# A change to a kernel

A Trainium2 kernel in raw Bass. Each change is traced through the code before it is run; then its result is given, and at the end why.

## The inputs

The reference program's inputs, by name, type and shape:

~~~text
x: float32 [6250, 96]
src: int32 [200000]
dst: int32 [200000]
edge_attr_96: float32 [200000, 96]
L0_gnn_W: float32 [96, 96]
L0_gnn_att_src: float32 [96]
L0_gnn_att_dst: float32 [96]
L0_gnn_bias: float32 [96]
L1_gnn_W_pre: float32 [96, 96]
L1_gnn_b_pre: float32 [96]
L1_gnn_W1: float32 [96, 96]
L1_gnn_b1: float32 [96]
L1_gnn_W2: float32 [96, 96]
L1_gnn_b2: float32 [96]
~~~

## The kernel

This version passes the check below.

~~~python
from contextlib import ExitStack
import concourse.bass as bass
from concourse import mybir
FP32 = mybir.dt.float32
INT32 = mybir.dt.int32
ALU = mybir.AluOpType
ACT = mybir.ActivationFunctionType
AX = mybir.AxisListType
P = 128
TILES = 8
SLOTS = 5
RING = 3
WIN = 72
FAR = 2.0 ** 50
NEG = -1e30
SLOPE = 0.2
EPS = 1e-5
CB = 4
def gnn(nc, x, src, dst, edge_attr, w0, att_src, att_dst, bias0, w_pre, b_pre, w1, b1, w2, b2, out):
    N, D = x.shape
    E = src.shape[0]
    GE = P * TILES
    GROUPS = -(-E // GE)
    ROUNDS = (GROUPS - 1) // SLOTS
    LAST = GROUPS - 1
    LAST_P = (E - LAST * GE) // TILES
    assert LAST == ROUNDS * SLOTS and LAST_P * TILES == E - LAST * GE
    D1 = D + 1
    D2 = D + 2
    CN = CB * P
    CHUNKS = -(-N // CN)
    LAST_N = N - (CHUNKS - 1) * CN
    assert LAST_N <= P and CHUNKS % RING == 1
    FULL = N // P
    NP = CHUNKS * CN
    assert NP >= N + WIN
    TG = GROUPS // 2
    assert GROUPS == 2 * TG and TG <= P
    MAXW = -(-(N - 1) // WIN)
    BITS = N.bit_length()
    ctx = ExitStack()
    with ctx:
        def sb(name, shape, dt=FP32):
            return ctx.enter_context(nc.sbuf_tensor(name, shape, dt))
        def sem(name):
            return ctx.enter_context(nc.semaphore(name))
        def sems(name, n):
            return [sem(f"{name}{i}") for i in range(n)]
        table0 = nc.dram_tensor("table0", (N, D2), FP32, kind="Internal").ap()
        table1 = nc.dram_tensor("table1", (N, D), FP32, kind="Internal").ap()
        iota = sb("iota", [P, NP], mybir.dt.int16)
        adst = sb("adst", [P, NP])
        peak = sb("peak", [P, NP])
        acc = sb("acc", [D1, NP])
        x1 = sb("x1", [P, NP // P, D])
        src_i = sb("src_i", [P, SLOTS, TILES], INT32)
        dst_i = sb("dst_i", [P, SLOTS, TILES], INT32)
        rows = sb("rows", [P, SLOTS, TILES * D2])
        attr = sb("attr", [P, SLOTS, TILES * D])
        onehot = sb("onehot", [P, SLOTS, TILES * WIN])
        other = sb("other", [P, TILES * WIN])
        score = sb("score", [P, TILES * WIN])
        top = sb("top", [P, WIN])
        top_col = sb("top_col", [WIN, 1])
        top_diag = sb("top_diag", [WIN, WIN])
        cand = sb("cand", [P, WIN])
        newp = sb("newp", [P, WIN])
        drop = sb("drop", [D1, WIN])
        fade = sb("fade", [D1, SLOTS, WIN])
        fade_x = sb("fade_x", [D1, WIN])
        onehot_x = sb("onehot_x", [P, TILES * WIN])
        no_node = sb("no_node", [P, TILES], INT32)
        far_dst = sb("far_dst", [P, SLOTS, TILES])
        ident = sb("ident", [P, P])
        ones = sb("ones", [P, P])
        zeros = sb("zeros", [P, P])
        w0x = sb("w0x", [D1, D2])
        w0t = sb("w0t", [D, D])
        att = sb("att", [D, 2])
        w0att = sb("w0att", [D, 2])
        w0dst = sb("w0dst", [D, P])
        w0both = sb("w0both", [D, P])
        turn_b = sb("turn_b", [D1, D1])
        w_prex = sb("w_prex", [D1, D])
        w1s = sb("w1s", [D, D])
        w2s = sb("w2s", [D, D])
        b1s = sb("b1s", [D, 1])
        b2s = sb("b2s", [D, 1])
        xs = sb("xs", [P, RING, CB * D])
        colw = sb("colw", [D1, RING, CN])
        colv = sb("colv", [D1, RING, CN])
        zcol = sb("zcol", [P, RING, CN])
        rowt = sb("rowt", [P, RING, CB * D2])
        rowu = sb("rowu", [P, RING, CB * D])
        den = sb("den", [P, RING, CB])
        rden = sb("rden", [P, RING, CB])
        bst = sb("bst", [P, CB, 6])
        mv = sb("mv", [P, RING, 2 * CB])
        var = sb("var", [P, RING, CB])
        rstd = sb("rstd", [P, RING, CB])
        newton = sb("newton", [P, CB])
        dsts = attr[0:TG, :, :].rearrange("p s n -> p (s n)")[:, 0:2 * GE].bitcast(INT32)\
            .rearrange("p (k e) -> p k e", k=2)
        low = sb("low", [TG, 2])
        high = sb("high", [TG, 2])
        steps_i = sb("steps_i", [TG, MAXW], INT32)
        more = sb("more", [TG, 2, MAXW])
        extra = sb("extra", [TG, 2])
        line = sb("line", [1, 2, GROUPS])
        upto = sb("upto", [1, GROUPS])
        run = sb("run", [1, GROUPS])
        win_tab = sb("win_tab", [1, 3, GROUPS], INT32)
        flat = onehot[0:1, :, :].rearrange("p s n -> p (s n)")
        flat_n = (CHUNKS - 1) * GROUPS
        begun = flat[:, 0:flat_n].rearrange("p (c g) -> p c g", g=GROUPS)
        ready = flat[:, flat_n:flat_n + (ROUNDS + 1) * (CHUNKS - 1)].rearrange("p (r c) -> p r c", c=CHUNKS - 1)
        since = sb("since", [1, CHUNKS - 1])
        ready_n = sb("ready_n", [1, ROUNDS + 1])
        due_tab = sb("due_tab", [1, 2, ROUNDS + 1], INT32)
        bank = [ctx.enter_context(nc.psum_tensor(f"bank{i}", [P, 512], FP32)) for i in range(8)]
        s_xa = sem("s_xa")
        s_xb = sem("s_xb")
        s_w0 = sem("s_w0")
        s_w = sem("s_w")
        s_turn = sem("s_turn")
        s_bias = sem("s_bias")
        s_dsts = sem("s_dsts")
        s_const = sem("s_const")
        s_fill = sem("s_fill")
        s_prep = sem("s_prep")
        s_prepc = sem("s_prepc")
        s_line = sem("s_line")
        s_tab0 = sem("s_tab0")
        s_tab = sem("s_tab")
        s_mark = sem("s_mark")
        s_v = sem("s_v")
        a_x = sem("a_x")
        a_t = sem("a_t")
        a_tc = sem("a_tc")
        a_row = sem("a_row")
        a_rowc = sem("a_rowc")
        a_keep = sem("a_keep")
        a_st = sems("a_st", RING)
        a_free = sem("a_free")
        a_h = sem("a_h")
        a_hc = sem("a_hc")
        a_col = sem("a_col")
        a_colc = sem("a_colc")
        a_peak = sem("a_peak")
        m_col = sem("m_col")
        m_t = sem("m_t")
        m_rden = sem("m_rden")
        m_th = sem("m_th")
        m_var = sem("m_var")
        m_dev = sem("m_dev")
        m_x1 = sem("m_x1")
        m_x1t = sem("m_x1t")
        m_colw = sem("m_colw")
        m_kc = sem("m_kc")
        m_kept = sem("m_kept")
        m_h = sem("m_h")
        m_g = sem("m_g")
        m_st = sem("m_st")
        m_v = sem("m_v")
        f_go = sem("f_go")
        f_y1 = sem("f_y1")
        f_g1 = sem("f_g1")
        f_y2 = sem("f_y2")
        f_g2 = sem("f_g2")
        f_s = sem("f_s")
        f_t = sem("f_t")
        f_var = sem("f_var")
        f_dev = sem("f_dev")
        f_o = sem("f_o")
        f_st = sem("f_st")
        f_v = sem("f_v")
        class Edge:
            def __init__(self, n):
                self.src = sems(f"e{n}_src", SLOTS)
                self.dst = sems(f"e{n}_dst", SLOTS)
                self.attr = sems(f"e{n}_attr", SLOTS)
                self.rows = sems(f"e{n}_rows", SLOTS)
                self.go = sem(f"e{n}_go")
                self.free = sem(f"e{n}_free")
                self.pad = sem(f"e{n}_pad")
                self.acc = sem(f"e{n}_acc")
                self.v = sem(f"e{n}_v")
        class Top:
            def __init__(self, n):
                self.top = sem(f"{n}_top")
                self.topt = sem(f"{n}_topt")
                self.away = sem(f"{n}_away")
                self.diag = sem(f"{n}_diag")
                self.topb = sem(f"{n}_topb")
                self.score = sem(f"{n}_score")
                self.w = sem(f"{n}_w")
        e0, e1 = Edge(0), Edge(1)
        t0, tx = Top("t0"), Top("tx")
        x0_acc, x1_acc = sem("x0_acc"), sem("x1_acc")
        x0_v, x1_v = sem("x0_v"), sem("x1_v")
        e0_far = sem("e0_far")
        e1_hot, e1_msg, x1_hot = sem("e1_hot"), sem("e1_msg"), sem("x1_hot")
        p_top, px_top = bank[0][0:WIN, 0:P], bank[3][0:WIN, 0:P]
        p_topb, px_topb = bank[1][:, 0:WIN], bank[4][:, 0:WIN]
        p_acc0, px_acc0 = bank[2][0:D1, 0:WIN], bank[5][0:D1, 0:WIN]
        p_node, p_node2 = bank[6], bank[7]
        p_acc1, px_acc1 = [bank[i][0:D, 0:WIN] for i in range(SLOTS)], bank[5][0:D, 0:WIN]
        assert SLOTS <= 5
        def by_tile(t):
            return t.rearrange("p (j n) -> p j n", j=TILES)
        def rows0(u):
            return rows[:, u, :].rearrange("p (j d) -> p j d", j=TILES)
        def rows1(u):
            return rows[:, u, 0:TILES * D].rearrange("p (j d) -> p j d", j=TILES)
        def over_tiles(t):
            return t[:, None, :].broadcast_to([P, TILES, WIN])
        def over_window(t):
            return t[:, :, None].broadcast_to([P, TILES, WIN])
        def by_block(t, w=D):
            return t[:, 0:CB * w].rearrange("p (b d) -> p b d", d=w)
        def columns(c):
            return bass.ds(c * CN, CN)
        def groups(eng, body, after_round=None):
            with eng.Fori(0, ROUNDS) as it:
                for u in range(SLOTS):
                    body(it * SLOTS + u, it, u)
                if after_round:
                    after_round(it)
            return body(LAST, ROUNDS, 0)
        chunk_regs = {}
        def due(eng, k, body):
            n = eng.value_load(due_tab[0:1, 0, bass.ds(k, 1)], min_val=0, max_val=CHUNKS - 1)
            with eng.If(n > 0):
                first = eng.value_load(due_tab[0:1, 1, bass.ds(k, 1)], min_val=0, max_val=CHUNKS - 2)
                if eng not in chunk_regs:
                    chunk_regs[eng] = eng.alloc_register("chunk")
                chunk_reg = chunk_regs[eng]
                eng.reg_mov(chunk_reg, first)
                with eng.Fori(0, n):
                    body(eng.snap(chunk_reg, min_val=0, max_val=CHUNKS - 2))
                    eng.reg_add(chunk_reg, chunk_reg, 1)
        def rest(eng, body):
            due(eng, ROUNDS, body)
            body(CHUNKS - 1, 1)
        def nodes(c, blocks):
            return bass.ds(c * CN, blocks * P)
        def chunks(eng, *stages, enter=None):
            most = max(lead for lead, _ in stages)
            rounds = (CHUNKS - most) // RING
            def peeled(t):
                for lead, body in stages:
                    if 0 <= t + lead < CHUNKS:
                        body(t + lead, (t + lead) % RING)
            for t in range(-most, 0):
                peeled(t)
            if enter:
                enter()
            with eng.Fori(0, rounds) as it:
                for u in range(RING):
                    for lead, body in stages:
                        body(it * RING + (u + lead), (u + lead) % RING)
            for t in range(rounds * RING, CHUNKS):
                peeled(t)
        class Steps:
            def __init__(self, eng, s, base, most):
                self.eng, self.s, self.base, self.n, self.most = eng, s, base, 0, most
            def step(self, ins):
                self.n += 1
                assert self.n <= self.most
                ins.then_inc(self.s, 1)
            def wait(self, n=None):
                self.eng.wait_ge(self.s, self.base + (n or self.n))
            def link(self, ins):
                self.step(ins)
                self.wait()
            def done(self):
                assert self.n == self.most
        block = ctx.enter_context(nc.Block())
        @block.sync
        def _(sp):
            part = 2 * CB
            sp.dma_start(w0x[0:D, 0:D], w0).then_inc(s_w0, 16)
            sp.dma_start(att[:, 0:1], att_src.rearrange("(d a) -> d a", a=1)).then_inc(s_w0, 16)
            sp.dma_start(att[:, 1:2], att_dst.rearrange("(d a) -> d a", a=1)).then_inc(s_w0, 16)
            sp.dma_start(x1[:, 0:part, :], x[0:part * P, :].rearrange("(b p) d -> p b d", p=P)).then_inc(s_xa, 16)
            sp.wait_ge(s_fill, 1)
            sp.dma_start(x1[:, part:FULL, :], x[part * P:FULL * P, :].rearrange("(b p) d -> p b d", p=P))\
                .then_inc(s_xb, 16)
            sp.dma_start(x1[0:N - FULL * P, FULL, :], x[FULL * P:N, :]).then_inc(s_xb, 16)
            sp.dma_start(w_prex[0:D, :], w_pre).then_inc(s_w, 16)
            sp.dma_start(w_prex[D:D1, :], b_pre.rearrange("(a d) -> a d", a=1)).then_inc(s_w, 16)
            sp.dma_start(w1s[:, :], w1).then_inc(s_w, 16)
            sp.dma_start(w2s[:, :], w2).then_inc(s_w, 16)
            sp.dma_start(b1s[:, :], b1.rearrange("(d a) -> d a", a=1)).then_inc(s_w, 16)
            sp.dma_start(b2s[:, :], b2.rearrange("(d a) -> d a", a=1)).then_inc(s_w, 16)
            sp.wait_ge(s_turn, 1)
            sp.dma_start(turn_b[D:D1, 0:D], bias0.rearrange("(a d) -> a d", a=1)).then_inc(s_bias, 16)
            def store_table():
                sp.sem_inc(a_free, RING)
                with sp.Fori(0, CHUNKS // RING) as it:
                    for u in range(RING):
                        c = it * RING + u
                        sp.wait_ge(a_rowc, c + 1)
                        sp.dma_start(table0[bass.ds(c * CN, CN), :].rearrange("(b p) d -> p b d", p=P),
                                     by_block(rowt[:, u, :], D2)).then_inc(a_st[u], 16)
                        sp.wait_ge(a_st[u], 16 * (it + 1))
                        sp.sem_inc(a_free, 1)
                sp.wait_ge(a_rowc, CHUNKS)
                sp.dma_start(table0[(CHUNKS - 1) * CN:N, :], rowt[0:LAST_N, 0, 0:D2]).then_inc(a_st[0], 16)
                sp.wait_ge(a_st[0], 16 * (CHUNKS // RING + 1))
            def load_edges(e, attrs):
                def body(g, it, u):
                    n = LAST_P * TILES if g is LAST else GE
                    m = n // TILES
                    sp.wait_ge(e.free, g + 1)
                    sp.dma_start(src_i[0:m, u, :], src[bass.ds(g * GE, n)].rearrange("(p j) -> p j", j=TILES))\
                        .then_inc(e.src[u], 16)
                    if g is LAST:
                        sp.dma_start(dst_i[:, u, :], no_node[:, :]).then_inc(e.pad, 16)
                        sp.wait_ge(e.pad, 16)
                    sp.dma_start(dst_i[0:m, u, :], dst[bass.ds(g * GE, n)].rearrange("(p j) -> p j", j=TILES))\
                        .then_inc(e.dst[u], 16)
                    if attrs:
                        sp.dma_start(attr[0:m, u, :],
                                     edge_attr[bass.ds(g * GE, n), :].rearrange("(p j) d -> p (j d)", j=TILES))\
                            .then_inc(e.attr[u], 16)
                return body
            store_table()
            groups(sp, load_edges(e0, False))
            sp.wait_ge(e0.free, GROUPS + SLOTS)
            groups(sp, load_edges(e1, True))
        @block.gpsimd
        def _(pool):
            pool.memset(ident[:, :], 0.0).then_inc(s_const, 1)
            pool.wait_ge(s_const, 1)
            pool.affine_select(out=ident[:, :], in_=ident[:, :], compare_op=ALU.not_equal, fill=1.0,
                               base=0, pattern=[[-1, P]], channel_multiplier=1).then_inc(s_const, 1)
            pool.iota(steps_i[:, :], pattern=[[WIN, MAXW]], base=WIN, channel_multiplier=0).then_inc(s_const, 1)
            pool.iota(iota[:, :], pattern=[[1, NP]], base=0, channel_multiplier=0).then_inc(s_const, 1)
            def gather(e, table, width):
                def body(g, it, u):
                    pool.wait_ge(e.src[u], 16 * (it + 1))
                    pool.sem_inc(e.go, 1)
                    for j in range(TILES):
                        pool.indirect_dma_start(rows[:, u, j * width:(j + 1) * width], None, table,
                                                bass.IndirectOffsetOnAxis(ap=src_i[:, u, j:j + 1], axis=0))\
                            .then_inc(e.rows[u], 16)
                return body
            pool.wait_ge(a_st[0], 16 * (CHUNKS // RING + 1))
            for u in range(1, RING):
                pool.wait_ge(a_st[u], 16 * (CHUNKS // RING))
            groups(pool, gather(e0, table0, D2))
            pool.wait_ge(m_st, 16 * CHUNKS)
            groups(pool, gather(e1, table1, D))
        @block.scalar
        def _(act):
            act.dma_start(dsts[:, 0, :], dst[0:TG * GE].rearrange("(p e) -> p e", e=GE)).then_inc(s_dsts, 16)
            act.dma_start(dsts[0:TG - 1, 1, :], dst[TG * GE:LAST * GE].rearrange("(p e) -> p e", e=GE))\
                .then_inc(s_dsts, 16)
            tail = E - LAST * GE
            rep = 64
            assert (GE - tail) % rep == 0 and tail >= rep
            act.dma_start(dsts[TG - 1:TG, 1, 0:tail], dst[LAST * GE:E].rearrange("(p e) -> p e", p=1))\
                .then_inc(s_dsts, 16)
            act.dma_start(dsts[TG - 1:TG, 1, tail:GE].rearrange("p (a b) -> p a b", b=rep),
                          dst[E - rep:E].rearrange("(p a b) -> p a b", p=1, a=1)
                          .broadcast_to([1, (GE - tail) // rep, rep])).then_inc(s_dsts, 16)
            def turned(c, u):
                act.wait_ge(a_t, c + 1)
                act.activation(colw[0:D, u, :], bank[u][0:D, :], ACT.Copy).then_inc(a_tc, 1)
            def back_copied(c, u):
                act.wait_ge(a_h, c + 1)
                act.activation(acc[:, columns(c)], bank[3 + u][0:D1, :], ACT.Copy).then_inc(a_hc, 1)
            def columns0(c, u):
                act.wait_ge(a_col, c + 1)
                act.activation(adst[:, columns(c)], bank[u][:, :], ACT.Copy)
                act.activation(zcol[:, u, :], bank[3 + u][:, :], ACT.Copy, scale=SLOPE).then_inc(a_colc, 1)
            act.wait_ge(s_fill, 2)
            chunks(act, (2, turned), (0, back_copied))
            chunks(act, (0, columns0))
            def away(g, it, u):
                first = act.value_load(win_tab[0:1, 0, bass.ds(g, 1)], min_val=0, max_val=(MAXW + 1) << BITS)
                act.reg_alu(act_lo, first, (1 << BITS) - 1, ALU.bitwise_and)
                lo = act.snap(act_lo, min_val=0, max_val=N - 1)
                act.wait_ge(e0.dst[u], 16 * (it + 1))
                act.activation(far_dst[:, u, :], dst_i[:, u, :], ACT.Copy, scale=-FAR).then_inc(e0_far, 1)
                act.wait_ge(e0_far, g + 1)
                for j in range(TILES):
                    last = act.activation(by_tile(onehot[:, u, :])[:, j, :], iota[:, bass.ds(lo, WIN)], ACT.Square,
                                          scale=FAR, bias=far_dst[:, u, j:j + 1])
                last.then_inc(t0.away, 1)
            act_lo = act.alloc_register("window")
            def weights(g, it, u):
                if g is not LAST:
                    away(g + 1, it + (u + 1) // SLOTS, (u + 1) % SLOTS)
                act.wait_ge(t0.score, g + 1)
                act.activation(fade[:, u, :], drop[:, :], ACT.Exp)
                act.activation(onehot[:, u, :], score[:, :], ACT.Exp).then_inc(t0.w, 1)
                further = act.value_load(win_tab[0:1, 1, bass.ds(g, 1)], min_val=0, max_val=MAXW)
                with act.If(further > 0):
                    before = act.value_load(win_tab[0:1, 2, bass.ds(g, 1)], min_val=0, max_val=GROUPS * MAXW)
                    with act.Fori(0, further) as k:
                        act.wait_ge(tx.score, before + k + 1)
                        act.activation(fade_x[:, :], drop[:, :], ACT.Exp)
                        act.activation(onehot_x[:, :], score[:, :], ACT.Exp).then_inc(tx.w, 1)
            act.wait_ge(s_tab, 2)
            def middle(c, blocks=CB):
                act.wait_ge(m_rden, c + 1)
                for b in range(blocks):
                    last = act.activation(rowu[:, 0, b * D:(b + 1) * D], p_node[:, b * D1:b * D1 + D], ACT.Tanh,
                                          scale=rden[:, 0, b:b + 1])
                last.then_inc(m_th, 1)
                act.wait_ge(m_var, c + 1)
                act.activation(var[:, 1, 0:blocks], var[:, 0, 0:blocks], ACT.Sqrt).then_inc(m_dev, 1)
                act.wait_ge(m_x1t, c + 1)
                act.activation(colw[0:D, 0, 0:blocks * P], p_node2[0:D, 0:blocks * P], ACT.Copy).then_inc(m_colw, 1)
                act.wait_ge(m_h, c + 1)
                act.activation(rowt[:, 0, 0:blocks * D], p_node2[:, 0:blocks * D], ACT.Gelu).then_inc(m_g, 1)
                act.wait_ge(m_g, c + 1)
                store(table1, c, blocks).then_inc(m_st, 16)
                act.activation(x1[:, bass.ds(c * CB, blocks), :], by_block(xs[:, 0, :])[:, 0:blocks, :], ACT.Copy)\
                    .then_inc(m_kept, 1)
                act.wait_ge(m_st, 16 * (c + 1))
            def store(dram, c, blocks):
                if blocks == CB:
                    return act.dma_start(dram[bass.ds(c * CN, CN), :].rearrange("(b p) d -> p b d", p=P),
                                         by_block(rowt[:, 0, :]))
                return act.dma_start(dram[c * CN:N, :], rowt[0:LAST_N, 0, 0:D])
            act.sem_inc(t0.w, 1)
            away(0, 0, 0)
            groups(act, weights, lambda it: due(act, it, middle))
            rest(act, middle)
            def final(c, blocks=CB):
                act.wait_ge(f_y1, c + 1)
                act.activation(colw[0:D, 0, 0:blocks * P], p_node[0:D, 0:blocks * P], ACT.Gelu, bias=b1s[:, 0:1])\
                    .then_inc(f_g1, 1)
                act.wait_ge(f_y2, c + 1)
                act.activation(colv[0:D, 0, 0:blocks * P], p_node2[0:D, 0:blocks * P], ACT.Gelu, bias=b2s[:, 0:1])\
                    .then_inc(f_g2, 1)
                act.wait_ge(f_var, c + 1)
                act.activation(var[:, 1, 0:blocks], var[:, 0, 0:blocks], ACT.Sqrt).then_inc(f_dev, 1)
                act.wait_ge(f_o, c + 1)
                store(out, c, blocks).then_inc(f_st, 16)
                act.wait_ge(f_st, 16 * (c + 1))
            with act.Fori(0, ROUNDS) as it:
                due(act, it, final)
            rest(act, final)
        @block.tensor
        def _(pe):
            pe.wait_ge(s_w0, 16 * 3)
            pe.wait_ge(s_const, 4)
            pe.wait_ge(s_fill, 2)
            pe.transpose(bank[7][0:D, 0:D], w0x[0:D, 0:D], ident[0:D, 0:D]).then_inc(s_prep, 1)
            pe.wait_ge(s_prepc, 1)
            pe.matmul(bank[7][0:D, 128:130], w0t[:, :], att[:, :], start=True, stop=True).then_inc(s_prep, 1)
            pe.wait_ge(s_prepc, 2)
            def turn(c, u):
                pe.wait_ge(a_x, c + 1)
                for b in range(CB):
                    last = pe.transpose(bank[u][0:D, b * P:(b + 1) * P], xs[:, u, b * D:(b + 1) * D], ident[:, :])
                last.then_inc(a_t, 1)
            def project(c, u):
                pe.wait_ge(a_tc, c + 1)
                for b in range(CB):
                    last = pe.matmul(bank[3 + u][:, b * D2:(b + 1) * D2], colw[:, u, b * P:(b + 1) * P], w0x[:, :],
                                     start=True, stop=True)
                last.then_inc(a_row, 1)
            def turn_back(c, u):
                pe.wait_ge(a_rowc, c + 1)
                for b in range(CB):
                    last = pe.transpose(bank[3 + u][0:D1, b * P:(b + 1) * P],
                                        rowt[:, u, b * D2:b * D2 + D1], ident[:, :])
                last.then_inc(a_h, 1)
            chunks(pe, (2, turn), (1, project), (0, turn_back))
            pe.wait_ge(s_tab0, 1)
            for k in range(2):
                pe.matmul(bank[7][0:1, k * TG:(k + 1) * TG], low[:, k:k + 1], ident[0:TG, 0:TG], start=True, stop=True)
                last = pe.matmul(bank[7][0:1, GROUPS + k * TG:GROUPS + (k + 1) * TG], extra[:, k:k + 1],
                                 ident[0:TG, 0:TG], start=True, stop=True)
            last.then_inc(s_line, 1)
            def by_column(c, u):
                xt = peak[0:D, columns(c)]
                pe.wait_ge(a_peak, c + 1)
                pe.matmul(bank[u][:, :], w0dst[:, :], xt, start=True, stop=True)
                pe.matmul(bank[3 + u][:, :], w0both[:, :], xt, start=True, stop=True).then_inc(a_col, 1)
            pe.wait_ge(a_hc, CHUNKS)
            pe.wait_ge(a_keep, CHUNKS)
            chunks(pe, (0, by_column))
            pe.wait_ge(a_peak, CHUNKS + RING)
            pe.matmul(p_acc0, zeros[:, 0:D1], zeros[:, 0:WIN], start=True, stop=True).then_inc(e0.acc, 1)
            pe.wait_ge(s_tab, 2)
            def spread_top(t, top_t, topb, n):
                pe.wait_ge(t.top, n)
                pe.transpose(top_t, top[:, :], ident[:, :]).then_inc(t.topt, 1)
                pe.wait_ge(t.diag, n)
                pe.matmul(topb, ones[0:WIN, :], top_diag[:, :], start=True, stop=True).then_inc(t.topb, 1)
            def window_sum(total, weights, u, tiles):
                for j in tiles:
                    last = pe.matmul(total, rows0(u)[:, j, 0:D1], by_tile(weights)[:, j, :],
                                     start=j == 0, stop=j == TILES - 1)
                return last
            def attend(g, it, u):
                further = pe.value_load(win_tab[0:1, 1, bass.ds(g, 1)], min_val=0, max_val=MAXW)
                with pe.If(further > 0):
                    before = pe.value_load(win_tab[0:1, 2, bass.ds(g, 1)], min_val=0, max_val=GROUPS * MAXW)
                    with pe.Fori(0, further) as k:
                        spread_top(tx, px_top, px_topb, before + k + 1)
                        pe.wait_ge(tx.w, before + k + 1)
                        window_sum(px_acc0, onehot_x[:, :], u, range(TILES)).then_inc(x0_acc, 1)
                if g is not LAST and u == SLOTS - 1:
                    due(pe, it, middle)
                pe.wait_ge(t0.w, g + 2)
                pe.wait_ge(e0.free, g + SLOTS)
                window_sum(p_acc0, onehot[:, u, :], u, range(TILES // 2))
                if g is not LAST:
                    spread_top(t0, p_top, p_topb, g + 2)
                window_sum(p_acc0, onehot[:, u, :], u, range(TILES // 2, TILES)).then_inc(e0.acc, 1)
            def middle(c, blocks=CB):
                pe.wait_ge(m_col, c + 1)
                for b in range(blocks):
                    last = pe.matmul(p_node[:, b * D1:(b + 1) * D1], colv[:, 0, b * P:(b + 1) * P], turn_b[:, :],
                                     start=True, stop=True)
                last.then_inc(m_t, 1)
                pe.wait_ge(m_x1, c + 1)
                for b in range(blocks):
                    last = pe.transpose(p_node2[0:D, b * P:(b + 1) * P], xs[:, 0, b * D:(b + 1) * D], ident[:, :])
                last.then_inc(m_x1t, 1)
                pe.wait_ge(m_colw, c + 1)
                for b in range(blocks):
                    last = pe.matmul(p_node2[:, b * D:(b + 1) * D], colw[:, 0, b * P:(b + 1) * P], w_prex[:, :],
                                     start=True, stop=True)
                last.then_inc(m_h, 1)
            pe.wait_ge(s_w, 16 * 6)
            pe.wait_ge(s_bias, 16)
            spread_top(t0, p_top, p_topb, 1)
            groups(pe, attend)
            rest(pe, middle)
            pe.matmul(p_acc1[SLOTS - 1], zeros[:, 0:D], zeros[:, 0:WIN], start=True, stop=True).then_inc(e1.acc, 1)
            def window1(total, hot, u, counted):
                for j in range(TILES):
                    last = pe.matmul(total, rows1(u)[:, j, :], by_tile(hot)[:, j, :],
                                     start=j == 0, stop=j == TILES - 1)
                last.then_inc(counted, 1)
            def gather_sum(g, it, u):
                pe.wait_ge(e1_hot, g + 1)
                pe.wait_ge(e1_msg, g + 1)
                window1(p_acc1[u], onehot[:, u, :], u, e1.acc)
                further = pe.value_load(win_tab[0:1, 1, bass.ds(g, 1)], min_val=0, max_val=MAXW)
                with pe.If(further > 0):
                    before = pe.value_load(win_tab[0:1, 2, bass.ds(g, 1)], min_val=0, max_val=GROUPS * MAXW)
                    with pe.Fori(0, further) as k:
                        pe.wait_ge(x1_hot, before + k + 1)
                        window1(px_acc1, onehot_x[:, :], u, x1_acc)
            def final(c, blocks=CB):
                pe.wait_ge(f_go, c + 1)
                pe.matmul(p_node[0:D, 0:blocks * P], w1s[:, :], acc[0:D, nodes(c, blocks)], start=True, stop=True)\
                    .then_inc(f_y1, 1)
                pe.wait_ge(f_g1, c + 1)
                pe.matmul(p_node2[0:D, 0:blocks * P], w2s[:, :], colw[0:D, 0, 0:blocks * P], start=True, stop=True)\
                    .then_inc(f_y2, 1)
                pe.wait_ge(f_s, c + 1)
                for b in range(blocks):
                    last = pe.transpose(p_node[:, b * D:(b + 1) * D], colv[0:D, 0, b * P:(b + 1) * P],
                                        ident[0:D, 0:D])
                last.then_inc(f_t, 1)
            groups(pe, gather_sum, lambda it: due(pe, it, final))
            rest(pe, final)
        @block.vector
        def _(v):
            v.sem_inc(e0.free, SLOTS - 1)
            v.sem_inc(e1.free, SLOTS - 1)
            v.memset(x1[:, N // P:NP // P, :], 0.0).then_inc(s_fill, 1)
            v.memset(ones[:, :], 1.0)
            v.memset(run[:, :], 1.0)
            v.memset(zeros[:, :], 0.0)
            v.memset(no_node[:, :], -1)
            v.memset(fade[:, :, :], 1.0)
            v.memset(colw[D:D1, :, :], 1.0)
            v.memset(w0x[D:D1, :], 0.0).then_inc(s_v, 1)
            v.wait_ge(s_v, 1)
            v.memset(w0x[D:D1, D:D1], 1.0)
            v.memset(w0x[0:D, D:D1], 0.0).then_inc(s_fill, 1)
            v.wait_ge(s_const, 2)
            v.tensor_copy(turn_b[:, :], ident[0:D1, 0:D1]).then_inc(s_turn, 1)
            v.wait_ge(s_prep, 1)
            v.tensor_copy(w0t[:, :], bank[7][0:D, 0:D]).then_inc(s_prepc, 1)
            v.wait_ge(s_prep, 2)
            v.tensor_copy(w0x[0:D, D1:D2], bank[7][0:D, 128:129])
            v.tensor_copy(w0att[:, :], bank[7][0:D, 128:130]).then_inc(s_v, 1)
            v.wait_ge(s_v, 2)
            v.tensor_scalar(w0dst[:, :], ones[0:D, :], w0att[:, 1:2], None, ALU.mult)
            v.tensor_scalar(w0both[:, :], ones[0:D, :], w0att[:, 0:1], w0att[:, 1:2], ALU.mult, ALU.add)\
                .then_inc(s_prepc, 1)
            v.wait_ge(s_xa, 16)
            def stage(c, u):
                v.tensor_copy(by_block(xs[:, u, :]), x1[:, bass.ds(c * CB, CB), :]).then_inc(a_x, 1)
            def keep_turned(c, u):
                v.wait_ge(a_tc, c + 1)
                v.tensor_copy(peak[0:D, columns(c)], colw[0:D, u, :]).then_inc(a_keep, 1)
            def copy_out(c, u):
                v.wait_ge(a_row, c + 1)
                v.wait_ge(a_free, c + 1)
                v.tensor_copy(rowt[:, u, :], bank[3 + u][:, 0:CB * D2]).then_inc(a_rowc, 1)
            chunks(v, (2, stage), (1, keep_turned), (0, copy_out), enter=lambda: v.wait_ge(s_xb, 32))
            v.sem_inc(a_peak, RING)
            v.wait_ge(s_dsts, 64)
            v.wait_ge(s_const, 4)
            v.tensor_reduce(low[:, :], dsts[:, :, :], AX.X, ALU.min)
            v.tensor_reduce(high[:, :], dsts[:, :, :], AX.X, ALU.max).then_inc(s_v, 1)
            v.wait_ge(s_v, 3)
            v.tensor_tensor(high[:, :], high[:, :], low[:, :], ALU.subtract).then_inc(s_v, 1)
            v.wait_ge(s_v, 4)
            v.tensor_tensor(more[:, :, :], high[:, :, None].broadcast_to([TG, 2, MAXW]),
                            steps_i[:, None, :].broadcast_to([TG, 2, MAXW]), ALU.is_ge).then_inc(s_v, 1)
            v.wait_ge(s_v, 5)
            v.tensor_reduce(extra[:, :], more[:, :, :], AX.X, ALU.add).then_inc(s_tab0, 1)
            v.wait_ge(s_line, 1)
            v.tensor_copy(line[:, :, :].rearrange("p a g -> p (a g)"), bank[7][0:1, 0:2 * GROUPS]).then_inc(s_v, 1)
            v.wait_ge(s_v, 6)
            v.tensor_copy(win_tab[:, 1, :], line[:, 1, :])
            v.scalar_tensor_tensor(win_tab[:, 0, :], line[:, 1, :], float(1 << BITS), line[:, 0, :], ALU.mult, ALU.add)
            v.tensor_tensor_scan(upto[:, :], run[:, :], line[:, 1, :], 0.0, ALU.mult, ALU.add).then_inc(s_v, 1)
            v.wait_ge(s_v, 7)
            v.tensor_tensor(win_tab[:, 2, :], upto[:, :], line[:, 1, :], ALU.subtract).then_inc(s_tab, 1)
            v.tensor_tensor(begun, line[:, 0, None, :].broadcast_to([1, CHUNKS - 1, GROUPS]),
                            iota[0:1, CN:CHUNKS * CN:CN][:, :, None].broadcast_to([1, CHUNKS - 1, GROUPS]),
                            ALU.is_lt).then_inc(s_v, 1)
            v.wait_ge(s_v, 8)
            v.tensor_tensor(begun, begun, iota[0:1, 1:GROUPS + 1][:, None, :].broadcast_to([1, CHUNKS - 1, GROUPS]),
                            ALU.mult).then_inc(s_v, 1)
            v.wait_ge(s_v, 9)
            v.tensor_reduce(since[:, :], begun, AX.X, ALU.max).then_inc(s_v, 1)
            v.wait_ge(s_v, 10)
            v.tensor_tensor(ready[:, :, :], since[:, None, :].broadcast_to([1, ROUNDS + 1, CHUNKS - 1]),
                            iota[0:1, SLOTS - 1:GROUPS + SLOTS - 1:SLOTS][:, :, None]
                            .broadcast_to([1, ROUNDS + 1, CHUNKS - 1]), ALU.is_le).then_inc(s_v, 1)
            v.wait_ge(s_v, 11)
            v.tensor_reduce(ready_n[:, :], ready[:, :, :], AX.X, ALU.add).then_inc(s_v, 1)
            v.memset(due_tab[:, 1, 0:1], 0)
            v.wait_ge(s_v, 12)
            v.tensor_copy(due_tab[:, 0, 0:1], ready_n[:, 0:1])
            v.tensor_tensor(due_tab[:, 0, 1:ROUNDS + 1], ready_n[:, 1:ROUNDS + 1], ready_n[:, 0:ROUNDS],
                            ALU.subtract)
            v.tensor_copy(due_tab[:, 1, 1:ROUNDS + 1], ready_n[:, 0:ROUNDS]).then_inc(s_tab, 1)
            v.wait_ge(s_tab, 2)
            def peaks(c, u):
                v.wait_ge(a_colc, c + 1)
                v.tensor_tensor(peak[:, columns(c)], bank[3 + u][:, :], zcol[:, u, :], ALU.max).then_inc(a_peak, 1)
            chunks(v, (0, peaks))
            v.wait_ge(a_peak, CHUNKS + RING)
            prev_reg = v.alloc_register("prev_window")
            now_reg = v.alloc_register("window")
            at_reg = v.alloc_register("at_window")
            def load_window(g):
                return v.value_load(win_tab[0:1, 0, bass.ds(g, 1)], min_val=0, max_val=(MAXW + 1) << BITS)
            windows = {}
            def set_window(before, now, u):
                if u == 0:
                    v.reg_mov(prev_reg, before)
                    v.reg_mov(now_reg, now)
                else:
                    windows["before"], windows["now"] = before, now
            def window(u, name):
                if u == 0:
                    windows["before"] = v.snap(prev_reg, min_val=0, max_val=N - 1)
                    windows["now"] = v.snap(now_reg, min_val=0, max_val=(MAXW + 1) << BITS)
                now = windows["now"]
                lo_reg, further_reg = v.alloc_register(f"lo_{name}"), v.alloc_register(f"further_{name}")
                v.reg_alu(lo_reg, now, (1 << BITS) - 1, ALU.bitwise_and)
                v.reg_alu(further_reg, now, BITS, ALU.logical_shift_right)
                lo = v.snap(lo_reg, True, min_val=0, max_val=N - 1)
                further = v.snap(further_reg, True, min_val=0, max_val=MAXW)
                return lo, further, windows["before"]
            def scores(st, lo, u):
                st.link(v.tensor_tensor(by_tile(other[:, :]), over_window(dst_i[:, u, :]),
                                        over_tiles(iota[:, bass.ds(lo, WIN)]), ALU.not_equal))
                st.link(v.scalar_tensor_tensor(by_tile(other[:, :]), by_tile(other[:, :]), NEG,
                                               over_window(rows0(u)[:, :, D1]), ALU.mult, ALU.add))
            def largest(t):
                v.tensor_reduce(top[:, :], other[:, :].rearrange("p (j n) -> p n j", j=TILES), AX.X, ALU.max)\
                    .then_inc(t.top, 1)
            def shift(st, lo):
                st.step(v.tensor_tensor(by_tile(score[:, :]), by_tile(other[:, :]),
                                        over_tiles(adst[:, bass.ds(lo, WIN)]), ALU.add))
            def new_peak(st, t, n, lo, p_top_, p_topb_, ahead=None):
                here = bass.ds(lo, WIN)
                v.wait_ge(t.topt, n)
                st.link(v.tensor_reduce(top_col[:, :], p_top_, AX.X, ALU.max))
                v.tensor_scalar(top_diag[:, :], ident[0:WIN, 0:WIN], top_col[:, 0:1], None, ALU.mult)\
                    .then_inc(t.diag, 1)
                v.scalar_tensor_tensor(score[:, :], score[:, :], SLOPE, score[:, :], ALU.mult, ALU.max)
                v.wait_ge(t.topb, n)
                st.link(v.tensor_tensor(cand[:, :], p_topb_, adst[:, here], ALU.add))
                st.link(v.scalar_tensor_tensor(cand[:, :], cand[:, :], SLOPE, cand[:, :], ALU.mult, ALU.max))
                st.link(v.tensor_tensor(newp[:, :], cand[:, :], peak[:, here], ALU.max))
                st.step(v.tensor_tensor(drop[:, :], peak[0:D1, here], newp[0:D1, :], ALU.subtract))
                v.tensor_tensor(by_tile(score[:, :]), by_tile(score[:, :]), over_tiles(newp[:, :]), ALU.subtract)\
                    .then_inc(t.score, 1)
                got = ahead() if ahead else None
                st.wait()
                st.step(v.tensor_tensor(peak[:, here], cand[:, :], peak[:, here], ALU.max))
                return got
            STEPS0 = 9
            STEPSX = 11
            def attend(g, it, u):
                lo, further, prev = window(u, f"0_{u}_{g is LAST}")
                st = Steps(v, e0.v, g * STEPS0, STEPS0)
                v.wait_ge(t0.away, g + 1)
                v.wait_ge(e0.rows[u], 16 * TILES * (it + 1))
                st.link(v.scalar_tensor_tensor(by_tile(other[:, :]), by_tile(onehot[:, u, :]), -1.0,
                                               over_window(rows0(u)[:, :, D1]), ALU.mult, ALU.add))
                largest(t0)
                v.wait_ge(t0.w, g + 1)
                shift(st, lo)
                after = new_peak(st, t0, g + 1, lo, p_top, p_topb, None if g is LAST else lambda: load_window(g + 1))
                before_here = bass.ds(prev, WIN)
                st.link(v.tensor_tensor(acc[:, before_here], acc[:, before_here], fade[:, (u - 1) % SLOTS, :], ALU.mult))
                v.wait_ge(e0.acc, g + 1)
                v.tensor_tensor(acc[:, before_here], acc[:, before_here], p_acc0, ALU.add).then_inc(e0.free, 1)
                st.done()
                with v.If(further > 0):
                    before = v.value_load(win_tab[0:1, 2, bass.ds(g, 1)], min_val=0, max_val=GROUPS * MAXW)
                    v.reg_mov(at_reg, lo)
                    with v.Fori(0, further) as k:
                        v.wait_ge(t0.w, g + 2)
                        v.reg_add(at_reg, at_reg, WIN)
                        at = v.snap(at_reg, min_val=0, max_val=N - 1)
                        n = v.snap(before + k, min_val=0, max_val=GROUPS * MAXW)
                        sx = Steps(v, x0_v, n * STEPSX, STEPSX)
                        scores(sx, at, u)
                        largest(tx)
                        shift(sx, at)
                        new_peak(sx, tx, n + 1, at, px_top, px_topb)
                        v.wait_ge(x0_acc, n + 1)
                        sx.link(v.tensor_tensor(acc[:, bass.ds(at, WIN)], acc[:, bass.ds(at, WIN)], fade_x[:, :], ALU.mult))
                        sx.link(v.tensor_tensor(acc[:, bass.ds(at, WIN)], acc[:, bass.ds(at, WIN)], px_acc0, ALU.add))
                        sx.done()
                if g is not LAST:
                    set_window(lo, after, (u + 1) % SLOTS)
                return lo
            def normed(st, y, blocks, made, rooted, n, to, given):
                for b in range(blocks):
                    last = v.bn_stats(bst[:, b, :], y[:, b, :])
                st.link(last)
                v.sem_inc(s_mark, 1)
                for b in range(blocks):
                    last = v.bn_aggr(mv[:, 0, 2 * b:2 * b + 2], bst[:, b, :])
                st.link(last)
                here = slice(0, blocks)
                v.tensor_scalar(var[:, 0, here], mv[:, 0, :].rearrange("p (b k) -> p b k", k=2)[:, here, 1], EPS, None,
                                ALU.add).then_inc(made, 1)
                v.wait_ge(rooted, n)
                st.link(v.reciprocal(rstd[:, 0, here], var[:, 1, here]))
                st.link(v.scalar_tensor_tensor(newton[:, here], var[:, 0, here], -0.5, rstd[:, 0, here],
                                               ALU.mult, ALU.mult))
                st.link(v.tensor_tensor(newton[:, here], newton[:, here], rstd[:, 0, here], ALU.mult))
                st.link(v.scalar_tensor_tensor(rstd[:, 0, here], newton[:, here], 1.5, rstd[:, 0, here],
                                               ALU.add, ALU.mult))
                for b in range(blocks):
                    last = v.tensor_scalar(to[:, b, :], y[:, b, :], mv[:, 0, 2 * b:2 * b + 1], rstd[:, 0, b:b + 1],
                                           ALU.subtract, ALU.mult)
                last.then_inc(given, 1)
            def middle(c, blocks=CB):
                st = Steps(v, m_v, c * 8, 8)
                v.tensor_copy(colv[:, 0, 0:blocks * P], acc[:, nodes(c, blocks)]).then_inc(m_col, 1)
                v.wait_ge(m_t, c + 1)
                st.link(v.tensor_scalar(den[:, 0, 0:blocks], by_block(p_node[:, :], D1)[:, 0:blocks, D], 1e-16, None,
                                        ALU.add))
                v.reciprocal(rden[:, 0, 0:blocks], den[:, 0, 0:blocks]).then_inc(m_rden, 1)
                v.wait_ge(m_th, c + 1)
                y = by_block(rowu[:, 0, :])[:, 0:blocks, :]
                st.link(v.tensor_tensor(y, y, x1[:, bass.ds(c * CB, blocks), :], ALU.add))
                normed(st, y, blocks, m_var, m_dev, c + 1, by_block(xs[:, 0, :]), m_x1)
                v.wait_ge(m_colw, c + 1)
                v.sem_inc(s_mark, 1)
                v.tensor_copy(acc[0:D, nodes(c, blocks)], colw[0:D, 0, 0:blocks * P]).then_inc(m_kc, 1)
                v.wait_ge(m_kc, c + 1)
                st.done()
            def middle_due(it):
                v.wait_ge(e0.free, it * SLOTS + 2 * SLOTS - 1)
                due(v, it, middle)
            set_window(0, load_window(0), 0)
            prev = groups(v, attend, middle_due)
            v.wait_ge(e0.acc, GROUPS + 1)
            v.tensor_tensor(acc[:, bass.ds(prev, WIN)], acc[:, bass.ds(prev, WIN)], fade[:, 0, :], ALU.mult).then_inc(s_v, 1)
            v.wait_ge(s_v, 13)
            v.tensor_tensor(acc[:, bass.ds(prev, WIN)], acc[:, bass.ds(prev, WIN)], p_acc0, ALU.add).then_inc(e0.free, 1)
            v.wait_ge(e0.free, GROUPS + SLOTS)
            rest(v, middle)
            v.wait_ge(m_kc, CHUNKS)
            def message(g, it, u):
                lo, further, prev = window(u, f"1_{u}_{g is LAST}")
                v.wait_ge(e1.dst[u], 16 * (it + 1))
                v.tensor_tensor(by_tile(onehot[:, u, :]), over_window(dst_i[:, u, :]),
                                over_tiles(iota[:, bass.ds(lo, WIN)]), ALU.is_equal).then_inc(e1_hot, 1)
                v.wait_ge(e1.rows[u], 16 * TILES * (it + 1))
                v.wait_ge(e1.attr[u], 16 * (it + 1))
                v.tensor_tensor(rows[:, u, 0:TILES * D], rows[:, u, 0:TILES * D], attr[:, u, :], ALU.mult)\
                    .then_inc(e1_msg, 1)
                v.wait_ge(e1.free, g + SLOTS - 1)
                v.wait_ge(e1.acc, g + 1)
                here = bass.ds(prev, WIN)
                v.tensor_tensor(acc[0:D, here], acc[0:D, here], p_acc1[(u - 1) % SLOTS], ALU.add).then_inc(e1.free, 1)
                after = None if g is LAST else load_window(g + 1)
                with v.If(further > 0):
                    before = v.value_load(win_tab[0:1, 2, bass.ds(g, 1)], min_val=0, max_val=GROUPS * MAXW)
                    v.reg_mov(at_reg, lo)
                    with v.Fori(0, further) as k:
                        v.reg_add(at_reg, at_reg, WIN)
                        at = v.snap(at_reg, min_val=0, max_val=N - 1)
                        v.tensor_tensor(by_tile(onehot_x[:, :]), over_window(dst_i[:, u, :]),
                                        over_tiles(iota[:, bass.ds(at, WIN)]), ALU.is_equal).then_inc(x1_hot, 1)
                        v.wait_ge(x1_acc, before + k + 1)
                        v.wait_ge(e1.free, g + SLOTS)
                        v.tensor_tensor(acc[0:D, bass.ds(at, WIN)], acc[0:D, bass.ds(at, WIN)], px_acc1, ALU.add)\
                            .then_inc(x1_v, 1)
                        v.wait_ge(x1_v, before + k + 1)
                if g is not LAST:
                    set_window(lo, after, (u + 1) % SLOTS)
                return lo
            def final(c, blocks=CB):
                st = Steps(v, f_v, c * 7, 7)
                v.sem_inc(f_go, 1)
                v.wait_ge(f_g2, c + 1)
                v.tensor_tensor(colv[0:D, 0, 0:blocks * P], colv[0:D, 0, 0:blocks * P], acc[0:D, nodes(c, blocks)],
                                ALU.add).then_inc(f_s, 1)
                v.wait_ge(f_t, c + 1)
                y = by_block(rowu[:, 0, :])[:, 0:blocks, :]
                st.link(v.tensor_tensor(y, by_block(p_node[:, :])[:, 0:blocks, :], x1[:, bass.ds(c * CB, blocks), :],
                                        ALU.add))
                normed(st, y, blocks, f_var, f_dev, c + 1, by_block(rowt[:, 0, :]), f_o)
                v.wait_ge(f_o, c + 1)
                st.done()
            def final_due(it):
                v.wait_ge(e1.free, it * SLOTS + 2 * SLOTS - 1)
                due(v, it, final)
            set_window(0, load_window(0), 0)
            prev = groups(v, message, final_due)
            v.wait_ge(e1.acc, GROUPS + 1)
            v.wait_ge(e1.free, GROUPS + SLOTS - 1)
            v.tensor_tensor(acc[0:D, bass.ds(prev, WIN)], acc[0:D, bass.ds(prev, WIN)], p_acc1[0], ALU.add)\
                .then_inc(e1.free, 1)
            v.wait_ge(e1.free, GROUPS + SLOTS)
            rest(v, final)
_INS = ['x', 'src', 'dst', 'edge_attr_96', 'L0_gnn_W', 'L0_gnn_att_src', 'L0_gnn_att_dst', 'L0_gnn_bias',
        'L1_gnn_W_pre', 'L1_gnn_b_pre', 'L1_gnn_W1', 'L1_gnn_b1', 'L1_gnn_W2', 'L1_gnn_b2']
def kernel(**inputs):
    import numpy as _np
    import concourse.bacc as _bacc
    from concourse import mybir as _mybir
    from concourse.bass_utils import run_bass_kernel_spmd as _run
    nc = _bacc.Bacc("TRN2", target_bir_lowering=False, num_devices=1)
    arrays, args = {}, []
    for name in _INS:
        a = _np.ascontiguousarray(inputs[name])
        arrays[f"in_{name}_dram"] = a
        args.append(nc.dram_tensor(f"in_{name}_dram", a.shape, _mybir.dt.from_np(a.dtype), kind="ExternalInput").ap())
    shape = inputs['x'].shape
    args.append(nc.dram_tensor("out_0_dram", shape, _mybir.dt.float32, kind="ExternalOutput").ap())
    gnn(nc, *args)
    r = _run(nc, [arrays], core_ids=[0])
    return r.results[0]["out_0_dram"]
~~~

## The check

Each version is built for the chip and then run in the instruction-level simulator with its race detector on. The run must end, and the outputs must be finite and agree with the reference within bounds. A version can fail by a data race, a semaphore race, a deadlock, NaN or inf, wrong values, a read of memory that it has not written, or a refusal by the build. The simulator fills memory that was never written with NaN and refuses most reads of bytes that still belong to an earlier tile.

## Change 1, to the kernel above

~~~diff
--- before.py
+++ after.py
@@ -142,10 +142,10 @@
         a_keep = sem("a_keep")
         a_st = sems("a_st", RING)
         a_free = sem("a_free")
+        a_col = sem("a_col")
+        a_colc = sem("a_colc")
         a_h = sem("a_h")
         a_hc = sem("a_hc")
-        a_col = sem("a_col")
-        a_colc = sem("a_colc")
         a_peak = sem("a_peak")
         m_col = sem("m_col")
         m_t = sem("m_t")
@@ -368,15 +368,15 @@
             def turned(c, u):
                 act.wait_ge(a_t, c + 1)
                 act.activation(colw[0:D, u, :], bank[u][0:D, :], ACT.Copy).then_inc(a_tc, 1)
-            def back_copied(c, u):
-                act.wait_ge(a_h, c + 1)
-                act.activation(acc[:, columns(c)], bank[3 + u][0:D1, :], ACT.Copy).then_inc(a_hc, 1)
             def columns0(c, u):
                 act.wait_ge(a_col, c + 1)
                 act.activation(adst[:, columns(c)], bank[u][:, :], ACT.Copy)
                 act.activation(zcol[:, u, :], bank[3 + u][:, :], ACT.Copy, scale=SLOPE).then_inc(a_colc, 1)
+                act.wait_ge(a_h, c + 1)
+                act.activation(acc[0:D, columns(c)], bank[6][0:D, :], ACT.Copy).then_inc(a_hc, 1)
             act.wait_ge(s_fill, 2)
-            chunks(act, (2, turned), (0, back_copied))
+            act.sem_inc(a_hc, 1)
+            chunks(act, (0, turned))
             chunks(act, (0, columns0))
             def away(g, it, u):
                 first = act.value_load(win_tab[0:1, 0, bass.ds(g, 1)], min_val=0, max_val=(MAXW + 1) << BITS)
@@ -465,13 +465,7 @@
                     last = pe.matmul(bank[3 + u][:, b * D2:(b + 1) * D2], colw[:, u, b * P:(b + 1) * P], w0x[:, :],
                                      start=True, stop=True)
                 last.then_inc(a_row, 1)
-            def turn_back(c, u):
-                pe.wait_ge(a_rowc, c + 1)
-                for b in range(CB):
-                    last = pe.transpose(bank[3 + u][0:D1, b * P:(b + 1) * P],
-                                        rowt[:, u, b * D2:b * D2 + D1], ident[:, :])
-                last.then_inc(a_h, 1)
-            chunks(pe, (2, turn), (1, project), (0, turn_back))
+            chunks(pe, (1, turn), (0, project))
             pe.wait_ge(s_tab0, 1)
             for k in range(2):
                 pe.matmul(bank[7][0:1, k * TG:(k + 1) * TG], low[:, k:k + 1], ident[0:TG, 0:TG], start=True, stop=True)
@@ -483,7 +477,9 @@
                 pe.wait_ge(a_peak, c + 1)
                 pe.matmul(bank[u][:, :], w0dst[:, :], xt, start=True, stop=True)
                 pe.matmul(bank[3 + u][:, :], w0both[:, :], xt, start=True, stop=True).then_inc(a_col, 1)
-            pe.wait_ge(a_hc, CHUNKS)
+                pe.wait_ge(a_hc, c + 1)
+                pe.matmul(bank[6][0:D, :], w0x[0:D, 0:D], xt, start=True, stop=True).then_inc(a_h, 1)
+            pe.wait_ge(a_rowc, CHUNKS)
             pe.wait_ge(a_keep, CHUNKS)
             chunks(pe, (0, by_column))
             pe.wait_ge(a_peak, CHUNKS + RING)
@@ -576,6 +572,7 @@
             v.memset(no_node[:, :], -1)
             v.memset(fade[:, :, :], 1.0)
             v.memset(colw[D:D1, :, :], 1.0)
+            v.memset(acc[D:D1, :], 1.0)
             v.memset(w0x[D:D1, :], 0.0).then_inc(s_v, 1)
             v.wait_ge(s_v, 1)
             v.memset(w0x[D:D1, D:D1], 1.0)
~~~

### Trace

1. The diff, hunk by hunk.
   - Declarations: `a_col` and `a_colc` move above `a_h` and `a_hc`. Names are unchanged.
   - Scalar: `back_copied` goes. `columns0` gains a wait on `a_h`, a copy `bank[6][0:D]` to `acc[0:D, columns(c)]`, and an increment of `a_hc`. A `sem_inc(a_hc, 1)` is added. The first pipeline becomes `(0, turned)`.
   - Tensor, first pipeline: `turn_back` goes, with its wait on `a_rowc` and its increment of `a_h`. Leads become `(1, turn), (0, project)`.
   - Tensor, `by_column`: a third matmul into `bank[6]` reading `w0x` and `xt`, after a wait on `a_hc`, incrementing `a_h`. The wait `a_hc >= CHUNKS` before the loop becomes `a_rowc >= CHUNKS`.
   - Vector: a memset of `acc[D:D1, :]` to 1.0.

2. Declarations. Only the allocation order changes. Every use is by name, so this closes.

3. Values. `w0x[0:D, 0:D]` as the stationary operand with `xt` (D by 512) gives the transpose of x times w0, shape D by 512 in fp32. That is exactly 2048 bytes, one bank. The old `acc` rows 0 to D-1 held the transposed first D columns of `rowt`, which is the same product. Old row D came from `w0x[D:D1, D:D1] = 1` times the ones row of `colw`, so 1.0 everywhere, padding included. The memset supplies that. With D = 96, as the input name `edge_attr_96` suggests, the start partition is 96, as for the `colw` memset. Values agree if the order holds.

4. Does losing `turn_back` free `bank[3 + u]` too early? Take chunk 0 in bank 3 and chunk 3 in the same bank. `project(3)` waits `a_tc >= 4`, which needs `turned(3)`, which needs `turn(3)`, which waits `a_x >= 4`. Vector's chunk loop at t = 1 issues `stage(3)`, after `copy_out(0)` at t = 0. VectorE's queue is strict FIFO, and the chain arrives through `stage(3)`'s completion increment, so the read of bank 3 precedes. The same chain serves a middle chunk c against c + 3. It closes.

5. Do `xs`, `bank[u]` and `colw` stay guarded? `stage(3)` follows `copy_out(0)`, which waited `a_row >= 1`, hence `project(0)`, `turned(0)` and `turn(0)` are over. `turn(3)` needs that `stage(3)`. `turned(3)` rewrites `colw` slot 0 after `turn(3)`, issued after `project(0)`; `keep_turned(0)` precedes `stage(3)` on Vector. These close. Vector's rewrites of `rowt` are still gated by `a_free`.

6. Entry to `by_column`. `a_rowc >= CHUNKS` covers Vector's reads of banks 3 to 5; it also implies all `project` and hence all `turned` reads of banks 0 to 2. `a_keep >= CHUNKS` covers the writes of `peak[0:D]`. Reads of `w0x` follow the earlier preparation. Closed.

7. Is there a deadlock on `a_hc`? It starts at 1. At c = 0 Tensor passes 1, issues the third matmul, `a_h` = 1; Scalar copies, `a_hc` = 2. At c = 1 the wait is 2. At c = CHUNKS-1 the wait is CHUNKS, met by the copy of the previous chunk. For c = 3, `a_peak >= 4` needs `peaks(0)`, which needs only `a_colc` = 1. No cycle appears, and the single `bank[6]` is not overwritten before its copy finishes.

8. Who else touches the new matmul's inputs? `xt` is `peak[0:D, columns(c)]`. Vector overwrites the same columns: `v.tensor_tensor(peak[:, columns(c)], bank[3 + u][:, :], zcol[:, u, :], ALU.max)`, after `v.wait_ge(a_colc, c + 1)`. Formerly `a_col` sat on the last matmul that read `xt`, so the chain `a_col`, `a_colc`, `peaks` put every read first. Does that chain still cover all reads?
   - c = 0: Tensor issues the `w0dst` matmul and the `w0both` matmul, the latter incrementing `a_col` to 1. The third matmul, still reading columns 0 to 511 of `peak`, comes after.
   - Scalar passes `a_col >= 1`, runs two copies and raises `a_colc` to 1. Its wait on `a_h` comes after that increment.
   - Vector passes `a_colc >= 1` and writes `peak` columns 0 to 511. It never waits on `a_h` or `a_hc`.

9. Can another edge order the third matmul before `peaks(0)`? Its completion is published only by `a_h`. Scalar uses it after `a_colc` = 1. The next Scalar increment of `a_colc`, to 2, would carry it, but `peaks(0)` asks only for 1. `a_hc >= 1` is met by the initial increment and says nothing about Vector. So the read and the write are unordered.

10. A middle chunk, c = 4: Tensor's third matmul waits `a_hc >= 5`, the copy of chunk 3, and reads columns 2048 to 2559. `peaks(4)` waits `a_colc >= 5`, raised from `a_col` = 5 before `a_h` reaches 5. The last chunk has the same shape. In typical timing the two Scalar copies may outlast the matmul, but no semaphore forces that. The Trainium skill's overview states that engines are independent and that unsynced access to the same memory is a hazard.

11. The other new accesses. The first Vector read of `acc` in `attend` follows `t0.away`, which Scalar increments after all its copies in strict FIFO order. Later Tensor use of `bank[6]` in `middle` follows waits on `t0.w`, which Scalar raises after the last copy of that bank. The row D memset is disjoint from Scalar's `acc[0:D]` writes. These close.

12. Weighing. Arithmetic, slots and the `a_h`/`a_hc` handshake hold. The unprotected pair is Tensor's third matmul reading `peak[0:D, columns(c)]` against Vector's `peaks` write, unordered for every chunk and met first at chunk 0. Wrong values would need an unlucky timing, whereas the missing order exists on every schedule. The expected outcome is a report from the race detector on `peak`.

Verdict before the run: it fails with a data race (chance of passing: 5 in 100).

### Result

The version failed with a data race.

~~~text
RaceCondition: Single-core race (core 0)
WRITE(peak) without proper synchronization with prior op READ(peak) which is PE instruction #113, but this WRITE is only synchronized with PE instructions through #112.
Prior Instruction I-1585 :  PE Matmult wait:S[a_hc]>=R[PE_tmp_1573] out=[dt.float32@bank6_set:[[512, 96], [1, 512]]] in=[dt.float32@peak_set:R[PE_tmp_1580][[6656, 96], [1, 512]], dt.float32@w0x_set:[[98, 96], [1, 96]]] start_tensor_calc=True stop_tensor_calc=True tile_size=(128, 128) tile_position=(0, 0)  update:S[a_h]++1
Current Instruction I-2866 : DVE TensorTensor out=[dt.float32@peak_set:R[DVE_tmp_2871][[6656, 128], [1, 512]]] in=[dt.float32@bank3_set:[[512, 128], [1, 512]], dt.float32@zcol_set:[[1536, 128], [1, 512]]] op=AluOpType.max  update:S[a_peak]++1
~~~

## Trying a fix

Steps 8 and 9 found this fault. The prior READ(`peak`), PE #113, writes `bank6_set` and increments `a_h`; the DVE write is synchronized only through #112, whose `a_col` precedes it. Placing the `bank[6]` matmul ahead makes the existing `a_col` increment cover every read, without another Vector wait.

~~~diff
--- before.py
+++ after.py
@@ -476,8 +476,8 @@
                 xt = peak[0:D, columns(c)]
                 pe.wait_ge(a_peak, c + 1)
+                pe.wait_ge(a_hc, c + 1)
+                pe.matmul(bank[6][0:D, :], w0x[0:D, 0:D], xt, start=True, stop=True).then_inc(a_h, 1)
                 pe.matmul(bank[u][:, :], w0dst[:, :], xt, start=True, stop=True)
                 pe.matmul(bank[3 + u][:, :], w0both[:, :], xt, start=True, stop=True).then_inc(a_col, 1)
-                pe.wait_ge(a_hc, c + 1)
-                pe.matmul(bank[6][0:D, :], w0x[0:D, 0:D], xt, start=True, stop=True).then_inc(a_h, 1)
             pe.wait_ge(a_rowc, CHUNKS)
             pe.wait_ge(a_keep, CHUNKS)
~~~

The last read of `xt` now carries `a_col`, so `a_colc` orders all three reads before `peaks`. The moved wait `a_hc >= c + 1` needs only the copy of chunk c - 1, or the initial increment at chunk 0, so it adds no cycle. Counts and values stay the same. The remaining risk is a second race hidden in the shortened first pipeline, but its reuse chains appear closed. Chance of passing: 91 in 100.

The patched version passed the check.

The pass confirms that the reordered `by_column` closes the race in the simulator and leaves no other fault reported; the patched version was not run on a chip. The patch cures the fault. It gives up one overlap: the `w0dst` and `w0both` matmuls of chunk c now also wait for Scalar's copy of chunk c - 1 out of `bank[6]`. Another place to mend is `peaks`, with a wait on `a_h` for c + 1.

## Why change 1 failed

The rule comes from the message and the code: an overwrite must be ordered after every earlier read of the bytes has ended. In the original kernel the `w0both` matmul was the last reader of `xt`, so `a_col` protected `peak`. The Trainium skill's PSUM page says matmuls complete in program order, which is why the increment of `a_col` on the last of the three matmuls suffices.

A chip has the same missing order. Damage depends on timing: Scalar's two copies may usually hide it (not run).

The trace in hindsight. The verdict before the run was right. Steps 8 and 9 decided it, naming the exact pair.

Step 9 says "Its completion is published only by `a_h`". False: the next chunk's `a_col` increment (value 2 for chunk 0) also implies it, since matmuls complete in order. `peaks(0)` asks only for `a_colc` = 1, so the verdict stands.

Step 10 says `a_colc` is "raised from `a_col` = 5 before `a_h` reaches 5". False: neither order is forced; `a_h` may reach 5 first.

Step 3 inferred D = 96 from an input name; the message's `[512, 96]` settles it. The first run stopped at the race, but the patched version passes with the same values, memset and `a_hc` start, settling those doubts in the simulator.

To carry over. When an instruction is added that reads a buffer another engine later overwrites, check that the count on which the overwrite waits implies the end of the new read too: it must be raised by that reader or by something ordered after it, not only by an earlier instruction.
